# A change to a kernel

A Trainium2 kernel in raw Bass. Each change is traced through the code before it is run; then its result is given, and at the end why.

## The inputs

The reference program's inputs, by name, type and shape:

~~~text
L0_attn_hidden_states: float32 [1, 2048, 128]
L0_attn_w_attn: float32 [128, 384]
L0_attn_b_attn: float32 [384]
L0_attn_w_proj: float32 [128, 128]
L0_attn_b_proj: float32 [128]
L0_ffn_w_gate: float32 [352, 128]
L0_ffn_w_up: float32 [352, 128]
L0_ffn_w_down: float32 [128, 352]
~~~

## The kernel

This version passes the check below. Parts that the changes do not touch are left out, as marked.

~~~python
from contextlib import ExitStack
import concourse.bass as bass
from concourse import mybir
F32 = mybir.dt.float32
BF16 = mybir.dt.bfloat16
I32 = mybir.dt.int32
ALU = mybir.AluOpType
ACT = mybir.ActivationFunctionType
AX_X = mybir.AxisListType.X
P = 128
S, D = 2048, 128
NT = S // P
NH = 16
HD = D // NH
SCALE = float(HD) ** -0.5
GQ = 512
NG = S // GQ
TPG = GQ // P
NQ = NH // 4
PARTS = 3
ROWS = PARTS * PARTS * HD
ROWS_PAD = 96
MROW = ROWS_PAD
F = 352
BLK = 16
FCH = [(0, 128), (128, 128), (256, 96)]
XW = S + 6 * P + F
NB = XW // BLK
VC = HD + 1
RING = 4
SB = 3
WORK = 4
OUT_BANK = 7
LAG = 3
NEG = -1e30
EPS = 1e-5
LIST = P * (S // P + 1)
BELOW_TIE = 1.0 - 3 * 2.0 ** -23
EXPONENT = 0x7F800000
ROUND = 1.5 * 2.0 ** 22
ROWS_LATER = 3
SOON, SOON_MORE = 2, 32
FFN_AT = 30
FFN_GAP = 125
BEFORE_TURNS = 12
PARTS_STAGES, SILU_STAGES = 5, 9
WEIGHT = 1.14
GROUPS = [3, 2, 1, 0]
TILES = [TPG * g + a for g in GROUPS for a in range(TPG)]
FIRST_LEAD = 40 + 3 * 16
SLACK = 4000
SPEED = 1.15
def plan():
    units = [(g, hq) for g in GROUPS for hq in range(NQ)]
    steps = [(u, b) for u, (g, _) in enumerate(units) for b in reversed(range(TPG * g, NT))]
    maxes = []
    for u, (g, hq) in enumerate(units):
        for a in range(TPG):
            for j in range(4):
                for c in range(g, NG):
                    work = TPG - a if c == g else TPG
                    maxes.append((("max", u, a, j, c), work))
        maxes.append((("parts", u), 0))
    step_work = [4 * min(b - TPG * units[u][0] + 1, TPG) for u, b in steps]
    total = sum(w for _, w in maxes)
    unit_work = [sum(w for (v, _), w in zip(steps, step_work) if v == u) for u in range(len(units))]
    order, pair_vec = [], []
    done = ahead = i = 0
    rows_at = None
    vec_time = pool_time = 0.0
    late = []
    urgent = []
    stages = []
    def some_maxes(goal):
        nonlocal i, ahead, vec_time, rows_at
        while i < len(maxes) and (ahead < goal or maxes[i][1] == 0):
            item, work = maxes[i]
            i += 1
            if item[0] == "parts":
                stages[0:0] = [("parts", item[1], k) for k in range(PARTS_STAGES)]
                continue
            if rows_at is not None and i >= rows_at[0]:
                order.append(rows_at[1])
                rows_at = None
            order.append(item)
            ahead += work
            vec_time += 64 + WEIGHT * P * work
            flush(False)
    def flush(whole):
        nonlocal vec_time, pool_time, rows_at
        for item in urgent:
# ... lines 92 to 108 left out
        if whole and rows_at is not None:
            order.append(rows_at[1])
            rows_at = None
    def due(n, *kinds):
        for at, item in list(late):
            if at <= n and item[0] in kinds:
                late.remove((at, item))
                if item[0] == "silu":
                    stages.extend(("silu", item[1], k) for k in range(SILU_STAGES))
                    continue
                order.append(item)
                after = {"down": "sum", "close": "norm", "project": "add"}.get(item[0])
                if after:
                    urgent.append((after, item[1]))
    now = 0
    at, passed = [], 0
    for n, w in enumerate(step_work):
        while len(at) < NT and passed >= FFN_AT + FFN_GAP * len(at):
            at.append(n)
        passed += w
    for i_, n in enumerate(at):
        late += [(n, ("gu", i_)), (n, ("curve", i_)), (n + 1, ("silu", i_))]
    some_maxes(BEFORE_TURNS * TPG)
    order += [("wT", m) for m in range(3)] + [("xqT", c) for c in range(NG)]
    some_maxes(FIRST_LEAD)
    for n in range(len(steps) + LAG + 7):
        now = n
        if n < len(steps):
            done += step_work[n]
        start = ahead
        soon = steps[min(n + SOON, len(steps) - 1)][0]
        late_unit = min(steps[min(n, len(steps) - 1)][0] // NQ * NQ + 2 * NQ, len(units))
        goal = min(max(FIRST_LEAD + SPEED * done, sum(unit_work[:soon + 1]) + SOON_MORE), sum(unit_work[:late_unit]))
        for j in range(4):
            if n < len(steps):
                order.append(("st",) + steps[n] + (j,))
            some_maxes(start + (j + 1) / 5 * (goal - start))
            if i == len(maxes):
                flush(True)
            if j == 0:
                due(n, "evac", "gu")
            if j == 1:
                if 1 <= n <= len(steps):
                    order.append(("weigh",) + steps[n - 1])
                    size = step_work[n - 1] // 2 * P
                    for _ in range(2):
                        vec_end, pool_end = vec_time + 60 + 1.05 * size, pool_time + 2.25 * size
                        pair_vec.append(vec_end < pool_end)
                        if vec_end < pool_end:
                            vec_time = vec_end
                        else:
                            pool_time = pool_end
                    if pool_time < vec_time - SLACK:
                        pool_time = vec_time - SLACK
                due(n, "silu", "quant")
            if j == 2:
                due(n, "close", "turn", "project", "curve", "hT", "down")
        if LAG <= n < len(steps) + LAG:
            u, b = steps[n - LAG]
            order.append(("pv", u, b))
            if b == TPG * units[u][0]:
                late.append((n + 1, ("evac", u)))
                late.append((n + 1, ("close", u)))
                if units[u][1] == NQ - 1:
                    late.append((n + 2, ("turn", u // NQ)))
                    late.append((n + 3, ("project", u // NQ)))
        some_maxes(goal)
    assert not (late or urgent or stages) and i == len(maxes)
    return units, steps, order, pair_vec
def build(nc, x, w_attn, b_attn, w_proj, b_proj, w_gate, w_up, w_down, out):
    units, steps, order, pair_vec = plan()
    max_items = [o for o in order if o[0] == "max"]
    max_no = {o: n for n, o in enumerate(max_items)}
    step_no = {s: n for n, s in enumerate(steps)}
    work_items = []
# ... lines 184 to 189 left out
    last_max = {u: max(max_no[o] for o in max_items if o[1] == u) for u in range(len(units))}
    def before(item, kind):
        return sum(1 for o in order[:order.index(item)] if o[0] == kind)
    def weighed(n, vec):
        return sum(1 for v in pair_vec[:n] if v == vec)
    def parts_of(u):
        g, hq = units[u]
        return g, hq, len(range(g, NG))
    with ExitStack() as ctx:
        def sb(name, shape, dt):
            return ctx.enter_context(nc.sbuf_tensor(name, shape, dt))
        def sem(name):
            return ctx.enter_context(nc.semaphore(name))
        psum = ctx.enter_context(nc.psum_tensor("psum", [P, 8, 512], F32))
# ... lines 204 to 206 left out
        ring_flat = ring[:].rearrange("p a b c -> p (a b c)")
        qv = ring_flat[:, 0:XW]
        qc = ring_flat[:, XW:2 * XW]
        kop = sb("kop", [P, NH, S], BF16)
        qop = sb("qop", [P, 2, NH, GQ], BF16)
# ... lines 212 to 214 left out
        vaug = sb("vaug", [P, NT, VC * NH + 32 - VC], F32)
# ... lines 216 to 231 left out
        identb = sb("identb", [P, P], BF16)
        tri_q = sb("tri_q", [P, P], BF16)
        tri_k = sb("tri_k", [P, P], BF16)
        st1 = sb("st1", [P, 6, NT], F32)
        amax = sb("amax", [P, NB], F32)
        sc = sb("sc", [P, NB], F32)
        famax = sb("famax", [P, F // BLK], F32)
        fsc = sb("fsc", [P, F // BLK], F32)
        qf = osb
        qr = ring_flat[:, 2 * XW:2 * XW + 2 * GQ].rearrange("p (t n) -> p t n", t=2)
        qpart = sb("qpart", [P, 2, PARTS, GQ], BF16)
        mxp = sb("mxp", [P, 2, TPG * 4, NG], F32)
        mneg = sb("mneg", [P, 2, TPG, 4], F32)
        mres = sb("mres", [P, 2, 2, TPG, 4], F32)
        mpart = sb("mpart", [P, 2, TPG, PARTS, 4], BF16)
        mrow = sb("mrow", [4 * PARTS, 2, GQ], BF16)
        inv_dram = nc.dram_tensor("inv_dram", [P * (S // P + 1)], F32, kind="Internal").ap()
        rows_dram = nc.dram_tensor("rows_dram", [P * LIST], F32, kind="Internal").ap()
        parts_dram = nc.dram_tensor("parts_dram", [2, PARTS, P, S], BF16, kind="Internal").ap()
        x_loaded = sem("x_loaded")
        w_loaded = sem("w_loaded")
        zeroed = sem("zeroed")
        pool_seq = sem("pool_seq")
        consts_ready = sem("consts_ready")
        iota_ready = sem("iota_ready")
# ... lines 257 to 264 left out
        xnT_ready = sem("xnT_ready")
        qkv_psum = sem("qkv_psum")
        qk_f32 = sem("qk_f32")
        part1_ready = sem("part1_ready")
        rest1_ready = sem("rest1_ready")
        part2_ready = sem("part2_ready")
        part3_ready = sem("part3_ready")
        v_ready = sem("v_ready")
        parts_stored = [sem(f"parts_stored{i}") for i in range(2)]
        kop_loaded = [sem(f"kop_loaded{c}") for c in range(NG)]
        qop_loaded = [sem(f"qop_loaded{c}") for c in range(NG)]
        ones_rows = sem("ones_rows")
        round_ready = sem("round_ready")
        wq_ready = sem("wq_ready")
        xq_ready = sem("xq_ready")
        xqT_psum = sem("xqT_psum")
        xqT_ready = sem("xqT_ready")
        wT_psum = sem("wT_psum")
        wT_ready = sem("wT_ready")
# ... lines 284 to 306 left out
        pv_done = sem("pv_done")
# ... lines 308 to 315 left out
        block = ctx.enter_context(nc.Block())
        def work_bank(n):
            return 3 + n % WORK
        def score_bank(e):
            return e % SB
        x_t = x[0].rearrange("(t p) d -> p t d", p=P)
        out_t = out[0].rearrange("(t p) d -> p t d", p=P)
        N_W = 10
        def load_qop(sp, gi):
            g = GROUPS[gi]
            cols = slice(GQ * g, GQ * (g + 1))
            if gi < 2:
                sp.wait_ge(ones_rows, 1)
            sp.wait_ge(parts_stored[0], 16 * (gi + 1))
            for i in range(PARTS):
                for j in range(PARTS):
                    r = HD * (PARTS * i + j)
                    sp.dma_start(qop[r:r + HD, gi % 2, :, :],
                                 parts_dram[0, i, :, cols].rearrange("(h d) n -> d h n", d=HD)
                                 ).then_inc(qop_loaded[g], 16)
        def slot(k):
            return ring[:, k % (2 * RING)]
        def weigh(eng, ops, u, b, vec, signal):
            g = units[u][0]
            d = b - TPG * g
            n = P * min(d + 1, TPG)
            s = step_no[(u, b)]
            x0 = S - P - P * d
# ... lines 344 to 352 left out
        def _(sp):
# ... lines 354 to 366 left out
            sp.dma_start(xw[:, S + 6 * P:XW], w_down).then_inc(w_loaded, 16)
            sp.dma_start(wp[:], w_proj).then_inc(w_loaded, 16)
            sp.wait_ge(inv_ready, 1)
            sp.dma_start(inv_dram.rearrange("(p n) -> p n", p=P), invd[:]).then_inc(inv_stored, 16)
            sp.wait_ge(inv_stored, 16)
            sp.dma_start(rows_dram.rearrange("(c y) -> c y", c=P),
                         bass.AP(inv_dram.tensor, 0, [[0, P], [1, LIST]])).then_inc(inv_stored, 16)
            sp.wait_ge(inv_stored, 32)
            sp.dma_start(dist[:], bass.AP(rows_dram.tensor, P - 1, [[LIST - 1, P], [1, S]])).then_inc(dist_loaded, 16)
            for ci, c in enumerate(GROUPS):
                cols = slice(GQ * c, GQ * (c + 1))
                for t in range(2):
                    n = 2 * ci + t
                    sp.wait_ge(part3_ready, n + 1)
                    sp.dma_start(parts_dram[t, :, :, cols].rearrange("i p n -> p i n"),
                                 qpart[:, t]).then_inc(parts_stored[t], 16)
                sp.wait_ge(parts_stored[1], 16 * (ci + 1))
                if ci == 0:
                    sp.wait_ge(ones_rows, 1)
                for i in range(PARTS):
                    for j in range(PARTS):
                        r = HD * (PARTS * i + j)
                        sp.dma_start(kop[r:r + HD, :, cols],
                                     parts_dram[1, j, :, cols].rearrange("(h d) n -> d h n", d=HD)
                                     ).then_inc(kop_loaded[c], 16)
                if ci < 2:
                    load_qop(sp, ci)
            for o in order:
                if o[0] == "rows":
                    u = o[1]
                    g, hq, _ = parts_of(u)
                    sp.wait_ge(mT_ready, u + 1)
                    for i in range(PARTS):
                        sp.dma_start(qop[MROW + i:MROW + i + 1, u // NQ % 2, 4 * hq:4 * hq + 4, :],
                                     mrow[4 * i:4 * i + 4, u % 2, :]).then_inc(mrow_loaded[u % 2], 16)
                if o[0] == "st" and o[3] == 3 and o[2] == TPG * units[o[1]][0] and units[o[1]][1] == NQ - 1:
                    gi = o[1] // NQ
                    if gi + 2 < NG:
                        sp.wait_ge(st_psum, 4 * (step_no[(o[1], o[2])] + 1))
                        load_qop(sp, gi + 2)
                if o[0] == "store":
                    g = GROUPS[o[1]]
                    sp.wait_ge(fin_ready, o[1] + 1)
                    sp.wait_ge(down_used, TPG * (o[1] + 1))
                    sp.dma_start(out_t[:, TPG * g:TPG * (g + 1), :],
                                 xin[:, TPG * g:TPG * (g + 1), :]).then_inc(stored, 16)
            sp.wait_ge(stored, 16 * NG)
        @block.gpsimd
        def _(pool):
            g_ = nc.gpsimd
            g_.memset(xw[:, S:S + 6 * P], 0.0).then_inc(zeroed, 1)
            g_.memset(ones[:], 1.0).then_inc(pool_seq, 1)
            g_.memset(identf[:], 0.0).then_inc(pool_seq, 1)
            g_.memset(identb[:], 0.0).then_inc(pool_seq, 1)
            g_.memset(tri_q[:], 0.0).then_inc(pool_seq, 1)
            g_.memset(tri_k[:], 0.0).then_inc(pool_seq, 1)
            g_.memset(mxp[:].rearrange("p a b c -> p (a b c)"), NEG).then_inc(pool_seq, 1)
            pool.wait_ge(pool_seq, 6)
            for m in (identf, identb):
                g_.affine_select(out=m[:], in_=m[:], compare_op=ALU.not_equal, fill=1.0, base=0,
                                 pattern=[[-1, P]], channel_multiplier=1).then_inc(consts_ready, 1)
            g_.affine_select(out=tri_q[:], in_=tri_q[:], compare_op=ALU.is_ge, fill=NEG, base=0,
                             pattern=[[1, P]], channel_multiplier=-1).then_inc(consts_ready, 1)
            g_.affine_select(out=tri_k[:], in_=tri_k[:], compare_op=ALU.is_ge, fill=NEG, base=0,
                             pattern=[[-1, P]], channel_multiplier=1).then_inc(consts_ready, 1)
            g_.memset(vaug[:].rearrange("p a b -> p (a b)"), 1.0).then_inc(consts_ready, 1)
            g_.iota(invd[:].bitcast(I32), pattern=[[-1, S // P + 1]], base=S,
                    channel_multiplier=-(S // P + 1)).then_inc(iota_ready, 1)
            pool.wait_ge(iota_ready, 1)
            pool.wait_ge(consts_ready, 5)
            g_.memset(kop[64:P].rearrange("p a b -> p (a b)").bitcast(F32), 0.0).then_inc(pool_seq, 1)
            pool.wait_ge(pool_seq, 7)
            g_.memset(qop[64:P].rearrange("p s a b -> p (s a b)").bitcast(F32), 0.0).then_inc(pool_seq, 1)
            pool.wait_ge(pool_seq, 8)
            g_.memset(kop[MROW:MROW + PARTS].rearrange("p a b -> p (a b)").bitcast(F32),
                      1.0019378662109375).then_inc(ones_rows, 1)
            pool.wait_ge(ones_rows, 1)
            pool.wait_ge(round_ready, 1)
            w = slice(S, XW)
            wb = slice(S // BLK, NB)
            g_.tensor_tensor(qv[:, w], qv[:, w], qc[:, w], ALU.add).then_inc(pool_seq, 1)
            pool.wait_ge(pool_seq, 9)
            g_.tensor_tensor(qv[:, w], qv[:, w], qc[:, w], ALU.subtract).then_inc(pool_seq, 1)
            pool.wait_ge(pool_seq, 10)
            g_.tensor_tensor(qv[:, w].rearrange("p (a b) -> p a b", b=BLK), qv[:, w].rearrange("p (a b) -> p a b", b=BLK),
                             sc[:, wb].rearrange("p (a o) -> p a o", o=1).to_broadcast([P, NB - S // BLK, BLK]),
                             ALU.mult).then_inc(wq_ready, 1)
            for o in order:
                if o[0] == "weigh":
                    if o[1:3] == steps[0]:
                        pool.wait_ge(dist_loaded, 16)
                    weigh(pool, g_, o[1], o[2], False, weighed_pool)
                if o[0] == "quant":
                    i = o[1]
                    v, c = fbuf[:, 2], fbuf[:, 1]
                    pool.wait_ge(fround_ready, i + 1)
                    g_.tensor_tensor(v, v, c, ALU.add).then_inc(hq_seq, 1)
                    pool.wait_ge(hq_seq, 2 * i + 1)
                    g_.tensor_tensor(v, v, c, ALU.subtract).then_inc(hq_seq, 1)
                    pool.wait_ge(hq_seq, 2 * i + 2)
                    g_.tensor_tensor(v.rearrange("p (a b) -> p a b", b=BLK), v.rearrange("p (a b) -> p a b", b=BLK),
                                     fsc[:].rearrange("p (a o) -> p a o", o=1).to_broadcast([P, F // BLK, BLK]),
                                     ALU.mult).then_inc(hq_ready, 1)
        @block.scalar
        def _(act):
            a_ = nc.scalar
            act.wait_ge(var_ready, 1)
            a_.activation(st1[:, 3], st1[:, 2], ACT.Sqrt).then_inc(std_ready, 1)
            for ci, c in enumerate(GROUPS):
                act.wait_ge(xnT_psum, ci + 1)
                a_.activation(xnT[:, GQ * c:GQ * (c + 1)], psum[:, c, :], ACT.Identity).then_inc(xnT_ready, 1)
            act.wait_ge(w_loaded, 16 * N_W)
            for ci, c in enumerate(GROUPS):
                for t in range(2):
                    n = 2 * ci + t
                    act.wait_ge(qkv_psum, 3 * ci + t + 1)
                    if ci >= 1:
                        act.wait_ge(part3_ready, n - 1)
                    a_.activation(qf[:, t], psum[:, 4 + t, :], ACT.Identity, bias=bqk[:, t:t + 1]).then_inc(qk_f32, 1)
                    act.wait_ge(qk_f32, n + 1)
                    if ci >= 1:
                        act.wait_ge(parts_stored[t], 16 * ci)
                    a_.activation(qpart[:, t, 0], qf[:, t], ACT.Identity).then_inc(part1_ready, 1)
                    act.wait_ge(rest1_ready, n + 1)
                    a_.activation(qpart[:, t, 1], qr[:, t], ACT.Identity).then_inc(part2_ready, 1)
                act.wait_ge(qkv_psum, 3 * ci + 3)
                act.wait_ge(consts_ready, 5)
                for a in range(TPG):
                    ins = a_.activation(
                        vaug[:, TPG * c + a, 0:VC * NH].rearrange("p (h e) -> p h e", e=VC)[:, :, 0:HD],
                        psum[:, 6, P * a:P * (a + 1)].rearrange("p (h d) -> p h d", d=HD), ACT.Identity)
                ins.then_inc(v_ready, 1)
            act.wait_ge(part3_ready, 2 * NG)
            for o in order:
                if o[0] == "wT":
                    m = o[1]
                    act.wait_ge(wT_psum, m + 1)
                    bank = work_bank(work_no[o])
                    if m < 2:
# ... lines 506 to 510 left out
                if o[0] == "xqT":
                    c = o[1]
                    act.wait_ge(xqT_psum, c + 1)
                    a_.activation(xqT[:, GQ * c:GQ * (c + 1)], psum[:, work_bank(work_no[o]), :],
                                  ACT.Identity).then_inc(xqT_ready, 1)
                if o[0] == "gu":
                    i = o[1]
                    if i == 0:
                        act.wait_ge(xq_ready, 1)
                    else:
                        act.wait_ge(hT_psum, i)
                    act.wait_ge(gu_psum, i + 1)
                    for m in range(2):
                        a_.activation(fbuf[:, m], psum[:, work_bank(work_no[("gate", "up")[m], i]), 0:F],
                                      ACT.Identity).then_inc(gu_copied, 1)
                if o[0] == "curve":
                    i = o[1]
                    act.wait_ge(gu_copied, 2 * i + 1)
                    a_.activation(fbuf[:, 2], fbuf[:, 0], ACT.Abs).then_inc(curve_seq, 1)
                    a_.activation(fbuf[:, 3], fbuf[:, 0], ACT.Relu, scale=-1.0).then_inc(curve_seq, 1)
                    act.wait_ge(curve_seq, 2 * i + 1)
                    a_.activation(fbuf[:, 2], fbuf[:, 2], ACT.Tanh, scale=0.5).then_inc(curve_ready, 1)
                    act.wait_ge(curve_seq, 2 * i + 2)
                    a_.activation(fbuf[:, 3], fbuf[:, 3], ACT.Exp, scale=-1.0).then_inc(curve_ready, 1)
                if o[0] == "hT":
                    i = o[1]
                    act.wait_ge(hT_psum, i + 1)
                    if i >= 2:
                        act.wait_ge(down_psum, i - 1)
                    bank = work_bank(work_no[o])
                    a_.activation(hT[:, i % 2, 0:2].rearrange("p k n -> p (k n)"), psum[:, bank, 0:2 * P], ACT.Identity)
                    k = FCH[2][1]
                    a_.activation(hT[0:k, i % 2, 2], psum[0:k, bank, 2 * P:3 * P], ACT.Identity).then_inc(hT_ready, 1)
                if o[0] == "st":
# ... lines 545 to 547 left out
                    e = 4 * s + j
                    act.wait_ge(st_psum, e + 1)
                    if s >= RING:
                        act.wait_ge(pv_done, s - RING + 1)
                    a_.activation(slot(e // 2)[:, j % 2, 0:n], psum[:, score_bank(e), 0:n],
                                  ACT.Exp, scale=SCALE).then_inc(exp_done, 1)
                if o[0] == "rows":
                    u = o[1]
                    act.wait_ge(mT_psum, u + 1)
                    if u >= 2:
                        act.wait_ge(mrow_loaded[u % 2], 16 * PARTS * (u // 2))
                    w = work_no[o]
                    a_.activation(mrow[:, u % 2, :], psum[0:4 * PARTS, work_bank(w), 0:GQ // 2].bitcast(BF16),
                                  ACT.Identity).then_inc(mT_ready, 1)
                if o[0] == "turn":
                    g = o[1]
                    act.wait_ge(attT_psum, g + 1)
                    if g >= 1:
                        act.wait_ge(proj_psum, g)
                    a_.activation(attT, psum[:, work_bank(work_no[o]), :], ACT.Identity).then_inc(attT_ready, 1)
                if o[0] == "evac":
                    u = o[1]
                    act.wait_ge(pv_done, step_no[(u, TPG * units[u][0])] + 1)
                    if u >= 2:
                        act.wait_ge(att_ready, u - 1)
                    a_.activation(osb[:, u % 2], psum[:, OUT_BANK, :], ACT.Identity).then_inc(o_ready, 1)
        @block.vector
        def _(vec):
            v_ = nc.vector
            count = [0]
            def seq(ins):
                count[0] += 1
                ins.then_inc(vec_seq, 1)
                vec.wait_ge(vec_seq, count[0])
            def spread(ap, n, k):
                return ap.rearrange("p (a o) -> p a o", o=1).to_broadcast([P, n, k])
            xn = xw[:, 0:S].rearrange("p (t d) -> p t d", d=D)
            sq = ring_flat[:, S:2 * S].rearrange("p (t d) -> p t d", d=D)
            vec.wait_ge(x_loaded, 16 * NG)
            seq(v_.tensor_reduce(st1[:, 0], xin[:], AX_X, ALU.add))
            seq(v_.tensor_scalar(st1[:, 1], st1[:, 0], 1.0 / D, None, ALU.mult))
# ... lines 589 to 597 left out
            seq(v_.reciprocal(st1[:, 5], st1[:, 4]))
            v_.tensor_tensor(xn, xn, spread(st1[:, 5], NT, D), ALU.mult).then_inc(xn_ready, 1)
            vec.wait_ge(iota_ready, 1)
            seq(v_.tensor_copy(invd[:], invd[:].bitcast(I32)))
            seq(v_.tensor_scalar(invd[:], invd[:], 1.0, None, ALU.max))
            v_.reciprocal(invd[:], invd[:]).then_inc(inv_ready, 1)
            def fp4_stage(n):
                xs = slice(0, S)
                if n == 0:
# ... lines 607 to 618 left out
                if n == 4:
                    v_.tensor_scalar(qc, qc, 1.0, ROUND, ALU.max, ALU.mult).then_inc(round_ready, 1)
                if n == 5:
                    vec.wait_ge(round_ready, 1)
# ... lines 623 to 637 left out
            for o in order:
                if o[0] == "silu":
# ... lines 640 to 668 left out
                    else:
                        v_.tensor_scalar(c, c, 1.0, ROUND, ALU.max, ALU.mult).then_inc(fround_ready, 1)
                if o[0] == "sum":
                    i = o[1]
# ... lines 673 to 677 left out
                if o[0] == "max":
# ... lines 679 to 683 left out
                    v_.tensor_reduce(mxp[:, u % 2, 4 * a + j, c - g:c - g + 1], psum[:, work_bank(work_no[o]), 0:n],
                                     AX_X, ALU.max).then_inc(max_used, 1)
                if o[0] == "parts":
                    _, u, k = o
# ... lines 688 to 726 left out
                if o[0] == "add":
                    g = GROUPS[o[1]]
                    res = xin[:, TPG * g:TPG * (g + 1), :]
                    vec.wait_ge(proj_psum, o[1] + 1)
                    if before(o, "sum") > 0:
                        vec.wait_ge(down_used, before(o, "sum"))
                    v_.tensor_tensor(res, psum[:, work_bank(work_no[("project", o[1])]), :].rearrange("p (t d) -> p t d", d=D), res,
                                     ALU.add).then_inc(fin_ready, 1)
        @block.tensor
        def _(pe):
            mm = nc.tensor.matmul
            pe.wait_ge(consts_ready, 5)
            pe.wait_ge(xn_ready, 1)
            for c in GROUPS:
                for t in range(TPG * c, TPG * (c + 1)):
                    ins = nc.tensor.transpose(psum[:, c, P * (t % TPG):P * (t % TPG + 1)],
                                              xw[:, P * t:P * (t + 1)], identf[:])
                ins.then_inc(xnT_psum, 1)
            pe.wait_ge(w_loaded, 16 * N_W)
            for ci, c in enumerate(GROUPS):
                pe.wait_ge(xnT_ready, ci + 1)
                for t in range(2):
                    if ci >= 1:
                        pe.wait_ge(qk_f32, 2 * (ci - 1) + t + 1)
                    mm(psum[:, 4 + t, :], wa[:, D * t:D * (t + 1)], xnT[:, GQ * c:GQ * (c + 1)],
                       start=True, stop=True).then_inc(qkv_psum, 1)
                if ci >= 1:
                    pe.wait_ge(v_ready, ci)
                for a in range(TPG):
                    o = psum[:, 6, P * a:P * (a + 1)]
                    mm(o, xnT[:, GQ * c + P * a:GQ * c + P * (a + 1)], wa[:, 2 * D:3 * D], start=True, stop=False)
                    ins = mm(o, ones[:], brow[:, 0:D], start=False, stop=True)
                ins.then_inc(qkv_psum, 1)
            def work_free(n):
                if n < WORK:
                    return
# ... lines 763 to 783 left out
                else:
                    pe.wait_ge(fin_ready, which + 1)
            pe.wait_ge(qk_f32, 2 * NG)
            pe.wait_ge(v_ready, NG)
            seen_k = [False] * NG
            seen_q = [False] * NG
            for o in order:
# ... lines 791 to 810 left out
                if o[0] == "gu":
                    i = o[1]
                    t = TILES[i]
                    if i == 0:
                        pe.wait_ge(wT_ready, 3)
                        pe.wait_ge(xqT_ready, NG)
                    for m, w in ((("gate", i), wgT), (("up", i), wuT)):
                        work_free(work_no[m])
# ... lines 819 to 826 left out
                if o[0] == "down":
                    pe.wait_ge(hT_ready, i + 1)
                    for m, (_, k) in enumerate(FCH):
                        mm(psum[:, bank, 0:D], hT[0:k, i % 2, m], wdT[0:k, m], start=(m == 0), stop=False)
                    mm(psum[:, bank, 0:D], ones[:], brow[:, D:2 * D], start=False, stop=True).then_inc(down_psum, 1)
                if o[0] == "max":
                    _, u, a, j, c = o
# ... lines 834 to 850 left out
                if o[0] == "rows":
# ... lines 852 to 854 left out
                    pe.wait_ge(mparts_ready, u + 1)
                    rows = psum[0:4 * PARTS, work_bank(w), 0:GQ // 2].bitcast(BF16)
                    for a in range(TPG):
                        ins = nc.tensor.transpose(rows[:, P * a:P * (a + 1)],
                                                  mpart[:, u % 2, a].rearrange("p i j -> p (i j)"), identb[:])
                    ins.then_inc(mT_psum, 1)
                if o[0] == "st":
                    _, u, b, j = o
                    g, hq, _ = parts_of(u)
                    e = 4 * step_no[(u, b)] + j
                    d = b - TPG * g
                    n = P * min(d + 1, TPG)
                    h = 4 * hq + j
                    if b == NT - 1 and j == 0:
                        pe.wait_ge(mrow_loaded[u % 2], 16 * PARTS * (u // 2 + 1))
                    if e >= SB:
                        pe.wait_ge(exp_done, e - SB + 1)
                    ins = mm(psum[:, score_bank(e), 0:n], kop[:, h, P * b:P * (b + 1)],
                             qop[:, u // NQ % 2, h, 0:n], start=True, stop=(d >= TPG))
                    if d < TPG:
                        ins = mm(psum[:, score_bank(e), P * d:P * (d + 1)], identb[:], tri_k[:],
                                 start=False, stop=True)
                    ins.then_inc(st_psum, 1)
                if o[0] == "pv":
                    _, u, b = o
                    g, hq, _ = parts_of(u)
                    s = step_no[(u, b)]
                    n = P * min(b - TPG * g + 1, TPG)
                    pe.wait_ge(weighed_vec, weighed(2 * s + 2, True))
                    pe.wait_ge(weighed_pool, weighed(2 * s + 2, False))
                    if b == NT - 1 and u >= 1:
                        pe.wait_ge(o_ready, u)
                    for j in range(4):
                        h = 4 * hq + j
                        ins = mm(psum[32 * j:32 * j + 32, OUT_BANK, 0:n], vaug[:, b, VC * h:VC * h + 32],
                                 slot(2 * s + j // 2)[:, j % 2, 0:n],
                                 start=(b == NT - 1), stop=(b == TPG * g))
                    ins.then_inc(pv_done, 1)
                if o[0] == "close":
                    u = o[1]
                    bank = work_bank(work_no[o])
                    work_free(work_no[o])
                    pe.wait_ge(o_ready, u + 1)
                    for a in range(TPG):
                        ins = nc.tensor.transpose(psum[:, bank, P * a:P * (a + 1)],
                                                  osb[:, u % 2, P * a:P * (a + 1)], identf[:])
                    ins.then_inc(oT_psum, 1)
# ... lines 902 to 918 left out
_INS = ['L0_attn_hidden_states', 'L0_attn_w_attn', 'L0_attn_b_attn', 'L0_attn_w_proj', 'L0_attn_b_proj',
        'L0_ffn_w_gate', 'L0_ffn_w_up', 'L0_ffn_w_down']
_OUTS = [((1, S, D), 'float32')]
def kernel(**inputs):
# ... lines 923 to 928 left out
    for name in _INS:
        a = _np.ascontiguousarray(inputs[name])
        arrays[f"in_{name}_dram"] = a
        args.append(nc.dram_tensor(f"in_{name}_dram", a.shape, _mybir.dt.from_np(a.dtype), kind="ExternalInput").ap())
    for i, (shape, dtype) in enumerate(_OUTS):
        dt = _mybir.dt.from_np(_np.dtype(dtype))
        args.append(nc.dram_tensor(f"out_{i}_dram", shape, dt, kind="ExternalOutput").ap())
# ... lines 936 to 940 left out
~~~

## The check

Each version is built for the chip and then run in the instruction-level simulator with its race detector on. The run must end, and the outputs must be finite and agree with the reference within bounds. A version can fail by a data race, a semaphore race, a deadlock, NaN or inf, wrong values, a read of memory that it has not written, or a refusal by the build. The simulator fills memory that was never written with NaN and refuses most reads of bytes that still belong to an earlier tile.

## Change 1, to the kernel above

~~~diff
--- before.py
+++ after.py
@@ -39,17 +39,18 @@
 EXPONENT = 0x7F800000
 ROUND = 1.5 * 2.0 ** 22
 ROWS_LATER = 3
-SOON, SOON_MORE = 2, 32
+SOON, SOON_MORE = 32, 24
 FFN_AT = 30
 FFN_GAP = 125
 BEFORE_TURNS = 12
 PARTS_STAGES, SILU_STAGES = 5, 9
-WEIGHT = 1.14
-GROUPS = [3, 2, 1, 0]
+WEIGHT = 1.1
+CHUNKS = [3, 2, 1, 0]
+PV_AT = 1
+GROUPS = [3, 1, 0, 2]
 TILES = [TPG * g + a for g in GROUPS for a in range(TPG)]
 FIRST_LEAD = 40 + 3 * 16
 SLACK = 4000
-SPEED = 1.15
 def plan():
     units = [(g, hq) for g in GROUPS for hq in range(NQ)]
     steps = [(u, b) for u, (g, _) in enumerate(units) for b in reversed(range(TPG * g, NT))]
@@ -71,6 +72,18 @@
     late = []
     urgent = []
     stages = []
+    corners = [(0, FIRST_LEAD)]
+    for u in range(1, len(units)):
+        need = (max(sum(unit_work[:u]) - SOON, 1), min(sum(unit_work[:u + 1]) + SOON_MORE, total))
+        while len(corners) > 1 and ((corners[-1][1] - corners[-2][1]) * (need[0] - corners[-2][0])
+                                    <= (need[1] - corners[-2][1]) * (corners[-1][0] - corners[-2][0])):
+            corners.pop()
+        corners.append(need)
+    def lead_at(work):
+        for (x0, y0), (x1, y1) in zip(corners, corners[1:]):
+            if work <= x1:
+                return y0 + (y1 - y0) * (work - x0) / (x1 - x0)
+        return total
     def some_maxes(goal):
         nonlocal i, ahead, vec_time, rows_at
         while i < len(maxes) and (ahead < goal or maxes[i][1] == 0):
@@ -136,9 +149,8 @@
         if n < len(steps):
             done += step_work[n]
         start = ahead
-        soon = steps[min(n + SOON, len(steps) - 1)][0]
         late_unit = min(steps[min(n, len(steps) - 1)][0] // NQ * NQ + 2 * NQ, len(units))
-        goal = min(max(FIRST_LEAD + SPEED * done, sum(unit_work[:soon + 1]) + SOON_MORE), sum(unit_work[:late_unit]))
+        goal = min(lead_at(done), sum(unit_work[:late_unit]))
         for j in range(4):
             if n < len(steps):
                 order.append(("st",) + steps[n] + (j,))
@@ -163,9 +175,11 @@
                 due(n, "silu", "quant")
             if j == 2:
                 due(n, "close", "turn", "project", "curve", "hT", "down")
+            if j == PV_AT and LAG <= n < len(steps) + LAG and step_work[n - LAG] == 4 * TPG:
+                order.append(("pv",) + steps[n - LAG] + (0,))
         if LAG <= n < len(steps) + LAG:
             u, b = steps[n - LAG]
-            order.append(("pv", u, b))
+            order.append(("pv", u, b, 1))
             if b == TPG * units[u][0]:
                 late.append((n + 1, ("evac", u)))
                 late.append((n + 1, ("close", u)))
@@ -238,6 +252,7 @@
         famax = sb("famax", [P, F // BLK], F32)
         fsc = sb("fsc", [P, F // BLK], F32)
         qf = osb
+        ones3 = ring_flat[0:PARTS, 8 * 2 * GQ - GQ:8 * 2 * GQ]
         qr = ring_flat[:, 2 * XW:2 * XW + 2 * GQ].rearrange("p (t n) -> p t n", t=2)
         qpart = sb("qpart", [P, 2, PARTS, GQ], BF16)
         mxp = sb("mxp", [P, 2, TPG * 4, NG], F32)
@@ -271,6 +286,10 @@
         part3_ready = sem("part3_ready")
         v_ready = sem("v_ready")
         parts_stored = [sem(f"parts_stored{i}") for i in range(2)]
+        ones_source = sem("ones_source")
+        k_zeroed = sem("k_zeroed")
+        q_zeroed = sem("q_zeroed")
+        vones_ready = sem("vones_ready")
         kop_loaded = [sem(f"kop_loaded{c}") for c in range(NG)]
         qop_loaded = [sem(f"qop_loaded{c}") for c in range(NG)]
         ones_rows = sem("ones_rows")
@@ -325,8 +344,8 @@
             g = GROUPS[gi]
             cols = slice(GQ * g, GQ * (g + 1))
             if gi < 2:
-                sp.wait_ge(ones_rows, 1)
-            sp.wait_ge(parts_stored[0], 16 * (gi + 1))
+                sp.wait_ge(q_zeroed, gi + 1)
+            sp.wait_ge(parts_stored[0], 16 * (CHUNKS.index(g) + 1))
             for i in range(PARTS):
                 for j in range(PARTS):
                     r = HD * (PARTS * i + j)
@@ -373,7 +392,7 @@
                          bass.AP(inv_dram.tensor, 0, [[0, P], [1, LIST]])).then_inc(inv_stored, 16)
             sp.wait_ge(inv_stored, 32)
             sp.dma_start(dist[:], bass.AP(rows_dram.tensor, P - 1, [[LIST - 1, P], [1, S]])).then_inc(dist_loaded, 16)
-            for ci, c in enumerate(GROUPS):
+            for ci, c in enumerate(CHUNKS):
                 cols = slice(GQ * c, GQ * (c + 1))
                 for t in range(2):
                     n = 2 * ci + t
@@ -381,16 +400,20 @@
                     sp.dma_start(parts_dram[t, :, :, cols].rearrange("i p n -> p i n"),
                                  qpart[:, t]).then_inc(parts_stored[t], 16)
                 sp.wait_ge(parts_stored[1], 16 * (ci + 1))
-                if ci == 0:
-                    sp.wait_ge(ones_rows, 1)
+                sp.wait_ge(k_zeroed, ci + 1)
                 for i in range(PARTS):
                     for j in range(PARTS):
                         r = HD * (PARTS * i + j)
                         sp.dma_start(kop[r:r + HD, :, cols],
                                      parts_dram[1, j, :, cols].rearrange("(h d) n -> d h n", d=HD)
                                      ).then_inc(kop_loaded[c], 16)
-                if ci < 2:
-                    load_qop(sp, ci)
+                if c in GROUPS[:2]:
+                    load_qop(sp, GROUPS.index(c))
+            sp.wait_ge(ones_source, 1)
+            sp.wait_ge(k_zeroed, NG)
+            sp.dma_start(kop[MROW:MROW + PARTS].rearrange("p h (s n) -> p (h s) n", n=2 * GQ),
+                         ones3.bitcast(BF16).rearrange("p (o n) -> p o n", o=1).to_broadcast(
+                             [PARTS, NH * S // (2 * GQ), 2 * GQ])).then_inc(ones_rows, 16)
             for o in order:
                 if o[0] == "rows":
                     u = o[1]
@@ -429,25 +452,34 @@
                              pattern=[[1, P]], channel_multiplier=-1).then_inc(consts_ready, 1)
             g_.affine_select(out=tri_k[:], in_=tri_k[:], compare_op=ALU.is_ge, fill=NEG, base=0,
                              pattern=[[-1, P]], channel_multiplier=1).then_inc(consts_ready, 1)
-            g_.memset(vaug[:].rearrange("p a b -> p (a b)"), 1.0).then_inc(consts_ready, 1)
             g_.iota(invd[:].bitcast(I32), pattern=[[-1, S // P + 1]], base=S,
                     channel_multiplier=-(S // P + 1)).then_inc(iota_ready, 1)
             pool.wait_ge(iota_ready, 1)
-            pool.wait_ge(consts_ready, 5)
-            g_.memset(kop[64:P].rearrange("p a b -> p (a b)").bitcast(F32), 0.0).then_inc(pool_seq, 1)
-            pool.wait_ge(pool_seq, 7)
-            g_.memset(qop[64:P].rearrange("p s a b -> p (s a b)").bitcast(F32), 0.0).then_inc(pool_seq, 1)
-            pool.wait_ge(pool_seq, 8)
-            g_.memset(kop[MROW:MROW + PARTS].rearrange("p a b -> p (a b)").bitcast(F32),
-                      1.0019378662109375).then_inc(ones_rows, 1)
-            pool.wait_ge(ones_rows, 1)
+            pool.wait_ge(consts_ready, 4)
+            def zero_k(ci):
+                c = CHUNKS[ci]
+                g_.memset(kop[64:P, :, GQ * c:GQ * (c + 1)].bitcast(F32), 0.0).then_inc(k_zeroed, 1)
+                pool.wait_ge(k_zeroed, ci + 1)
+            def zero_q(slot_):
+                g_.memset(qop[64:P, slot_].rearrange("p a b -> p (a b)").bitcast(F32), 0.0).then_inc(q_zeroed, 1)
+                pool.wait_ge(q_zeroed, slot_ + 1)
+            zero_k(0)
+            zero_q(0)
+            heads = vaug[:, :, 0:VC * NH].rearrange("p t (h e) -> p t h e", e=VC)
+            g_.memset(heads[:, :, :, HD:VC], 1.0).then_inc(vones_ready, 1)
+            g_.memset(vaug[:, :, VC * NH:], 1.0).then_inc(vones_ready, 1)
+            g_.memset(ones3, 1.0019378662109375).then_inc(ones_source, 1)
+            zero_k(1)
+            zero_q(1)
+            zero_k(2)
+            zero_k(3)
             pool.wait_ge(round_ready, 1)
             w = slice(S, XW)
             wb = slice(S // BLK, NB)
             g_.tensor_tensor(qv[:, w], qv[:, w], qc[:, w], ALU.add).then_inc(pool_seq, 1)
-            pool.wait_ge(pool_seq, 9)
+            pool.wait_ge(pool_seq, 7)
             g_.tensor_tensor(qv[:, w], qv[:, w], qc[:, w], ALU.subtract).then_inc(pool_seq, 1)
-            pool.wait_ge(pool_seq, 10)
+            pool.wait_ge(pool_seq, 8)
             g_.tensor_tensor(qv[:, w].rearrange("p (a b) -> p a b", b=BLK), qv[:, w].rearrange("p (a b) -> p a b", b=BLK),
                              sc[:, wb].rearrange("p (a o) -> p a o", o=1).to_broadcast([P, NB - S // BLK, BLK]),
                              ALU.mult).then_inc(wq_ready, 1)
@@ -472,11 +504,11 @@
             a_ = nc.scalar
             act.wait_ge(var_ready, 1)
             a_.activation(st1[:, 3], st1[:, 2], ACT.Sqrt).then_inc(std_ready, 1)
-            for ci, c in enumerate(GROUPS):
+            for ci, c in enumerate(CHUNKS):
                 act.wait_ge(xnT_psum, ci + 1)
                 a_.activation(xnT[:, GQ * c:GQ * (c + 1)], psum[:, c, :], ACT.Identity).then_inc(xnT_ready, 1)
             act.wait_ge(w_loaded, 16 * N_W)
-            for ci, c in enumerate(GROUPS):
+            for ci, c in enumerate(CHUNKS):
                 for t in range(2):
                     n = 2 * ci + t
                     act.wait_ge(qkv_psum, 3 * ci + t + 1)
@@ -490,7 +522,7 @@
                     act.wait_ge(rest1_ready, n + 1)
                     a_.activation(qpart[:, t, 1], qr[:, t], ACT.Identity).then_inc(part2_ready, 1)
                 act.wait_ge(qkv_psum, 3 * ci + 3)
-                act.wait_ge(consts_ready, 5)
+                act.wait_ge(vones_ready, 2)
                 for a in range(TPG):
                     ins = a_.activation(
                         vaug[:, TPG * c + a, 0:VC * NH].rearrange("p (h e) -> p h e", e=VC)[:, :, 0:HD],
@@ -735,15 +767,15 @@
         @block.tensor
         def _(pe):
             mm = nc.tensor.matmul
-            pe.wait_ge(consts_ready, 5)
+            pe.wait_ge(consts_ready, 4)
             pe.wait_ge(xn_ready, 1)
-            for c in GROUPS:
+            for c in CHUNKS:
                 for t in range(TPG * c, TPG * (c + 1)):
                     ins = nc.tensor.transpose(psum[:, c, P * (t % TPG):P * (t % TPG + 1)],
                                               xw[:, P * t:P * (t + 1)], identf[:])
                 ins.then_inc(xnT_psum, 1)
             pe.wait_ge(w_loaded, 16 * N_W)
-            for ci, c in enumerate(GROUPS):
+            for ci, c in enumerate(CHUNKS):
                 pe.wait_ge(xnT_ready, ci + 1)
                 for t in range(2):
                     if ci >= 1:
@@ -865,6 +897,8 @@
                     d = b - TPG * g
                     n = P * min(d + 1, TPG)
                     h = 4 * hq + j
+                    if e == 0:
+                        pe.wait_ge(ones_rows, 16)
                     if b == NT - 1 and j == 0:
                         pe.wait_ge(mrow_loaded[u % 2], 16 * PARTS * (u // 2 + 1))
                     if e >= SB:
@@ -876,20 +910,22 @@
                                  start=False, stop=True)
                     ins.then_inc(st_psum, 1)
                 if o[0] == "pv":
-                    _, u, b = o
+                    _, u, b, half = o
                     g, hq, _ = parts_of(u)
                     s = step_no[(u, b)]
                     n = P * min(b - TPG * g + 1, TPG)
+                    cols = slice(0, n // 2) if half == 0 else slice(n // 2 if n == GQ else 0, n)
                     pe.wait_ge(weighed_vec, weighed(2 * s + 2, True))
                     pe.wait_ge(weighed_pool, weighed(2 * s + 2, False))
                     if b == NT - 1 and u >= 1:
                         pe.wait_ge(o_ready, u)
                     for j in range(4):
                         h = 4 * hq + j
-                        ins = mm(psum[32 * j:32 * j + 32, OUT_BANK, 0:n], vaug[:, b, VC * h:VC * h + 32],
-                                 slot(2 * s + j // 2)[:, j % 2, 0:n],
-                                 start=(b == NT - 1), stop=(b == TPG * g))
-                    ins.then_inc(pv_done, 1)
+                        ins = mm(psum[32 * j:32 * j + 32, OUT_BANK, cols], vaug[:, b, VC * h:VC * h + 32],
+                                 slot(2 * s + j // 2)[:, j % 2, cols],
+                                 start=(b == NT - 1 and cols.start == 0), stop=(b == TPG * g and half == 1))
+                    if half == 1:
+                        ins.then_inc(pv_done, 1)
                 if o[0] == "close":
                     u = o[1]
                     bank = work_bank(work_no[o])
~~~

### Trace

1. The diff, hunk by hunk.
- Constants: `SOON, SOON_MORE`, `WEIGHT`, `PV_AT`; new `CHUNKS = [3, 2, 1, 0]`; `GROUPS = [3, 1, 0, 2]`, which reorders `units`, `steps`, `TILES`.
- `plan`: `corners`/`lead_at` give `goal`, still capped by `sum(unit_work[:late_unit])`.
- `plan`: a "pv" item with half 0 at `j == PV_AT` for steps of work 16; half 1 at the old place.
- `ones3`: `ring_flat[0:3, 7680:8192]`; semaphores `ones_source`, `k_zeroed`, `q_zeroed`, `vones_ready`.
- `load_qop`: waits on `q_zeroed` and `parts_stored[0]` by `CHUNKS.index(g)`.
- SP: loop over `CHUNKS`, `k_zeroed` waits, new DMA `ones3` to `kop[96:99]` on `ones_rows`.
- GpSimd: `kop`/`qop` zeroing in pieces, `vaug` memset only in the ones columns, `consts_ready` 4, `pool_seq` 7 and 8.
- ScalarE, TensorE: loops over `CHUNKS`; `vones_ready`; `ones_rows >= 16` at `e == 0`; pv split by `cols` in bank 7.

2. `ones3` placement. `XW` = 2048 + 768 + 352 = 3168. `qv` is 0:3168, `qc` 3168:6336, `qr` 6336:7360, `sq` 2048:4096. `ones3` at 7680:8192 touches none of them. With `slot(k) = ring[:, k % 8]` and two rows of 512 per slot, it is the second row of slot 7. Its first later writer is the exp of e = 15 (slot 7, j = 3), which waits `st_psum >= 16`; TensorE reached that only after `pe.wait_ge(ones_rows, 16)` at e = 0, so the DMA read has completed. The memset is ordered before the DMA by `sp.wait_ge(ones_source, 1)`.

3. The ones DMA. Destination: 16 heads × 2 pieces = 32 rows of 1024 bf16; source: 512 fp32 = 1024 bf16, broadcast to `NH * S // (2 * GQ)` = 32. Shapes and dtype agree, so no cast is needed on SP. The Trainium skill page "DMA: Bandwidth & Descriptors" allows a source that repeats; each destination element is named once. `sp.wait_ge(k_zeroed, NG)` puts it after all four zeroings of rows 96:99. `ones_rows` now has one incrementer, of 16.

4. Who reads `kop` rows 96:99 before that DMA lands? The "st" matmul reads `kop[:, h, ...]` on all 128 partitions and is held at e = 0. The "max" matmuls come earlier in `order` (`some_maxes(BEFORE_TURNS * TPG)` precedes the first "st"). Lines 834 to 850, their operands, are left out. The printed evidence: the "rows" DMA writes `qop[MROW + i, u // NQ % 2, 4*hq:4*hq+4]` while max matmuls of the next unit run on other heads, which does not settle the partition range. `ROWS_PAD = 96` equals `MROW` and has no other printed use. The question stays open; the printed lines show no unordered read.

5. GpSimd counts. `pool_seq`: six memsets give 6; the two removed memsets gave 7 and 8; the two `tensor_tensor` now give 7 and 8, matching the waits. `consts_ready`: four `affine_select` give 4; the two printed waiters on TensorE and GpSimd ask 4, the ScalarE wait for 5 is replaced. `zero_k` and `zero_q` wait on their own increment, so `k_zeroed >= ci + 1` names chunk `CHUNKS[ci]`, the same `c` SP loads at `ci`. Rows 64:72 of `kop` are zeroed and then loaded (r runs 0 to 64, `r + HD` = 72); the wait orders that.

6. `vaug`. Row width 9·16 + 23 = 167. Columns 9h+8 get 1.0, columns 144:167 get 1.0, ScalarE writes 9h..9h+7 for all 16 tiles over the four chunks. pv reads `VC*h : VC*h+32`, at h = 15 columns 135:167: all written. `vones_ready >= 2` is the full count, and TensorE's `pe.wait_ge(v_ready, NG)` carries the order to pv.

7. `load_qop`. ci = 0, c = 3: gi = 0, `q_zeroed >= 1`, `parts_stored[0] >= 16`. ci = 1, c = 2: no load. ci = 2, c = 1: gi = 1, slot 1, `q_zeroed >= 2`, `parts_stored[0] >= 48`. Could the fourth store fill that count? SP issues it only in ci = 3, after this blocking wait. Later gi = 2 (g = 0) waits 64; gi = 3 (g = 2) waits 32. At 32 the semaphore already stands at 64, met at gi = 2 on the same queue. Is 32 an ambiguous value? The third q store needs `part3_ready >= 5`, behind ScalarE's `act.wait_ge(parts_stored[t], 16 * ci)` = 32, so the second store completed before the third was issued.

8. Schedule. Unit work: g = 3: 4·10 = 40; g = 1: 4·(10 + 32) = 168; g = 0: 232; g = 2: 104. Max work per unit is the same. Corners: needs run (8,104), (48,144), (88,184), (128,352), (296,520); at (128,352) the test pops (88,184): 96·128 ≤ 264·88, and the earlier points likewise, so the curve is the concave hull above every need. At u = 1 the hull gives 88 + 264·8/128 ≈ 104.5 ≥ 104. So unit u's maxes plus 24 are placed 32 work units before unit u starts. "rows" placement and the `parts` stages go through `flush`, lines 92 to 108, left out; their timing is not traced.

9. The cap. During group gi the goal stops at the work of groups up to gi + 1. At the first step of gi + 1, maxes of gi + 2 may enter; they need slot `gi % 2`, loaded after `st_psum` of the last step of gi, already issued on TensorE. No cycle arises there. Maxes of unit 4 (g = 1) need `qop_loaded[1]` and `kop` chunks 1 to 3, all issued by SP before its `order` loop, as is the ones DMA, so the first "rows" DMA follows them without depending back.

10. pv halves. Half 0 exists when `step_work == 16`, that is n = 512; half 1 then takes `n // 2 : n` since `n == GQ`. For n < 512 only half 1 runs, on 0:n. Every unit's first step b = 15 has d ≥ 3, so n = 512: half 0 has `start=True` on columns 0:256, half 1 has `start=False` on 256:512. Does half 1 add onto the previous unit's sums? The Trainium skill page "PSUM — Partial Sum Buffer" states that the first matmul clears the bits of the whole bank on the quadrants written, and a later matmul overwrites where the bit is clear; it names disjoint columns with one first matmul as a working idiom. Each j writes its own quadrant `32*j`, cleared by half 0. Later steps add in both halves. The last step b = 4g has n = 128, half 1, `stop=True`.

11. Waits of the earlier half 0, at j = 1 of step n for step n − 3. The weigh of step n − 3 was placed in step n − 2. `o_ready >= u`: the last pv of unit u − 1 stands at step n − 1, its evac is due at step n, j = 0, ahead of j = 1 on ScalarE; it waits `pv_done` and `att_ready >= u - 2`, both from earlier items. `pv_done` still rises once per step, on the last matmul of half 1; matmuls complete in program order per the skill's tensor engine page, so half 0 is covered.

12. Weighing. No printed line gives a certain fault. The riskiest new access is the DMA into `kop[96:99]`, closed against the zeroing by `sp.wait_ge(k_zeroed, NG)` and against "st" by `pe.wait_ge(ones_rows, 16)`; its order against the unprinted max matmuls remains the open risk, a data race. Behind it ranks a deadlock from the new order. The forecast is a pass.

Verdict before the run: it passes the check (chance of passing: 62 in 100).

### Result

The version failed with a data race.

~~~text
RaceCondition: Serialization hazard (Pool instruction with Q7 core 4 writing SBUF partitions 64-79 then Pool instruction with Q7 core 0 writing SBUF partitions 64-79): the earlier instruction is Pool instruction #21 and engine Pool is only synchronized with Pool instructions through #19 when the current instruction issues; two Q7 cores both reading, or both writing, the same 16 SBUF partitions at the same time can corrupt data and hang the Pool engine (seen on trn2 hardware). Make the Pool engine wait for the earlier instruction's completion before it issues the current one.
Earlier instruction:
I-287 :  PL Memset out=[dt.float32@vaug_set+144:[[2672, 128], [167, 16], [1, 23]]] mode=Const constant=1065353216  update:S[vones_ready]++1
Current instruction:
I-289 :  PL Memset out=[dt.float32@kop_set+1049088:[[16384, 64], [1024, 16], [1, 256]]] mode=Const constant=0  update:S[k_zeroed]++1
~~~

## Trying a fix

I-287 is the `vaug[:, :, VC * NH:]` memset: offset 144, 128 partitions, 23 columns. I-289 is `zero_k(1)`: 1049088 = 64 * 16384 + 512, fp32 column 512 being bf16 column 1024 of `CHUNKS[1] = 2`. Cores count from the operand's start partition, so core 4 serves 64-79 of `vaug` and core 0 serves 64-79 of `kop[64:P]`. Pool's last wait before them is `q_zeroed >= 1` inside `zero_q(0)`; the two `vaug` memsets the change put after it raise `vones_ready`, which Pool never awaits. The `heads` memset has the same slip. Pool must await `vones_ready >= 2` before `zero_k(1)`. The `ones3` memset touches only partitions 0-2, so one wait directly before `zero_k(1)` covers both memsets and leaves `ones3` unheld.

~~~diff
--- before.py
+++ after.py
@@ -470,4 +470,5 @@
             g_.memset(vaug[:, :, VC * NH:], 1.0).then_inc(vones_ready, 1)
             g_.memset(ones3, 1.0019378662109375).then_inc(ones_source, 1)
+            pool.wait_ge(vones_ready, 2)
             zero_k(1)
             zero_q(1)
~~~

Only the two `vaug` memsets increment `vones_ready`, both before the wait in Pool's order, so 2 is their full count and cannot deadlock. Every later shift of start partition, back to 0 at the `tensor_tensor` included, follows a `k_zeroed` or `q_zeroed` wait. No count elsewhere changes. What remains is a fault that this one hid: the unprinted max matmuls against the ones DMA, or the new group order. A pass is the likelier result. Chance of passing: 80 in 100.

The patched version passed the check.

The run confirms that the wait for both `vaug` memsets removes the reported hazard and that no later fault shows; it does not test the `heads` part alone, and the patched version was not run on a chip. The patch cures the fault: both `vaug` memsets are complete before `zero_k(1)`. It gives up only their overlap with `zero_k(1)`. The wait could also stand directly after the second `vaug` memset, but would then hold back `ones3` too.

## Why change 1 failed

The message gives the deciding rule: two Q7 cores must not both write, or both read, the same 16 partitions at once; its two instructions show that this holds even for different tensors. The Trainium skill page "GPSIMD Engine Reference" agrees that consecutive Pool instructions are no barrier between cores. Before the change, `pool.wait_ge(consts_ready, 5)` counted the `vaug` memset ahead of `kop[64:P]`. On trn2 such a meeting has been seen to corrupt data and hang the engine; whether it happens depends on timing.

The trace in hindsight. Step 5 closed on counts: "four `affine_select` give 4; the two printed waiters on TensorE and GpSimd ask 4". It did not ask what the fifth increment had ordered. Step 6 checked the `vaug` memsets against ScalarE and pv only. No step looked at their GpSimd neighbours. The printed code showed the gap: in the passing kernel a `pool.wait_ge` stands before and after each memset on `64:P` or `MROW`, while the new code runs three memsets into `zero_k(1)` with none.

Step 12's "No printed line gives a certain fault" is false. In step 8, (88,184) is popped by 80·120 ≤ 248·80 against (8,104), not by "96·128 ≤ 264·88"; the hull is unchanged. The question of steps 4 and 12, the ones DMA against the max matmuls, is not settled by the printed lines; the check reported no race there.

To carry over. When GpSimd compute instructions are moved, split or given a new semaphore, list those that run with no completion wait between them, adjacent or not, with the start partition and range of each operand. Where two both write, or both read, the same partitions through operands that start at different ones, so that different cores serve them, a completion wait is needed between them, even when the tensors differ.
